# A change to a kernel

A Trainium2 kernel in Tile. Each change is traced through the code before it is run; then its result is given, and at the end why.

## The inputs

From the reference program:

~~~python
kernel_name = 'mk_conv_preact_d2_conv_nhwc128_a2a4be'
~~~

The reference program's inputs, by name, type and shape:

~~~text
x: float32 [1, 256, 256, 128]
L0_conv_ln_scale: float32 [128]
L0_conv_ln_bias: float32 [128]
L0_conv_Wq: float32 [128, 128]
L0_conv_Wk: float32 [128, 128]
L0_conv_Wv: float32 [128, 128]
L0_conv_Wb: float32 [128, 4]
L0_conv_Wg: float32 [128, 128]
L0_conv_Wo: float32 [128, 128]
L1_conv_w_in: float32 [512, 128]
L1_conv_conv_w: float32 [256, 1, 3, 3]
L1_conv_conv_b: float32 [256]
L1_conv_x_proj_w: float32 [4, 40, 256]
L1_conv_dt_w: float32 [4, 256, 8]
L1_conv_dt_b: float32 [4, 256]
L1_conv_A_logs: float32 [1024, 16]
L1_conv_Ds: float32 [1024]
L1_conv_ln_w: float32 [256]
L1_conv_ln_b: float32 [256]
L1_conv_w_out: float32 [128, 256]
~~~

## The kernel

This version passes the check below. Parts that the changes do not touch are left out, as marked.

~~~python
import math
from contextlib import ExitStack
import numpy as np
import concourse.bass as bass
import concourse.tile as tile
from concourse import mybir
from concourse._compat import with_exitstack
F32 = mybir.dt.float32
AF = mybir.ActivationFunctionType
ALU = mybir.AluOpType
AX = mybir.AxisListType
PSUM = bass.MemoryType.PSUM
ds = bass.ds
P = 128
N = 256
NT = N * N
C = 128
H, HD = 4, 32
DI = 256
NH = DI // P
DS = 16
DR = 8
KD = 4
T = 512
BLK = 2048
NB = NT // BLK
SPB = BLK // T
EPS = 1e-5
def bcast(ap, axis, shape):
    return ap.unsqueeze(axis).to_broadcast(shape)
class Consts:
    pass
def load_consts(tc, pool, io):
    nc = tc.nc
    c = Consts()
    c.ident = pool.tile([P, P], F32, name="ident")
    nc.sync.dma_start(out=c.ident, in_=io["c_ident"])
    c.group = pool.tile([P, P], F32, name="group")
    nc.sync.dma_start(out=c.group, in_=io["c_group"])
    c.eps = pool.tile([P, 1], F32, name="eps")
    nc.vector.memset(c.eps, EPS)
# ... lines 42 to 44 left out
def finish_group_stats(tc, pool, psum, c, stats, gn):
    nc = tc.nc
    mv = pool.tile([P, 2], F32, name="mv")
    nc.vector.bn_aggr(mv, stats)
    ps = psum.tile([P, 2], F32, name="gps")
    nc.tensor.matmul(ps[:, 0:1], c.group, mv[:, 0:1], start=True, stop=True)
    nc.vector.tensor_copy(gn[:, 0:1], ps[:, 0:1])
    d = pool.tile([P, 1], F32, name="d")
    nc.vector.tensor_tensor(d, mv[:, 0:1], gn[:, 0:1], ALU.subtract)
    t = pool.tile([P, 1], F32, name="t")
    nc.vector.scalar_tensor_tensor(t, d, d, mv[:, 1:2], ALU.mult, ALU.add)
    ps2 = psum.tile([P, 2], F32, name="gps")
    nc.tensor.matmul(ps2[:, 0:1], c.group, t, start=True, stop=True)
    sd = pool.tile([P, 1], F32, name="sd")
    nc.scalar.activation(sd, ps2[:, 0:1], AF.Sqrt, bias=c.eps)
    nc.vector.reciprocal(gn[:, 1:2], sd)
def group_stats(tc, io, c):
    nc = tc.nc
    x = io["x"].rearrange("b h w c -> (b h w) c")
    with tc.tile_pool(name="a_sb", bufs=3) as sb, tc.tile_pool(name="a_st", bufs=1) as one, tc.tile_pool(
        name="a_ps", bufs=3, space=PSUM
    ) as psum, tc.tile_pool(name="a_ps1", bufs=1, space=PSUM) as psum1:
        stats = one.tile([P, NT // T, 6], F32, name="stats")
        for b in range(NB):
            xb = sb.tile([P, BLK // P, C], F32, name="xb")
            nc.sync.dma_start(out=xb, in_=x[b * BLK : (b + 1) * BLK, :].rearrange("(j p) c -> p j c", p=P))
            xt = sb.tile([P, BLK], F32, name="xt")
            for s in range(SPB):
                ps = psum.tile([P, T], F32, name="ps")
                for j in range(T // P):
                    nc.tensor.transpose(ps[:, j * P : (j + 1) * P], xb[:, s * (T // P) + j, :], c.ident)
                nc.scalar.copy(xt[:, s * T : (s + 1) * T], ps)
                nc.vector.bn_stats(stats[:, b * SPB + s, :], xt[:, s * T : (s + 1) * T])
            nc.scalar.dma_start(out=io["xT"][:, b * BLK : (b + 1) * BLK], in_=xt)
        finish_group_stats(tc, one, psum1, c, stats.rearrange("p a b -> p (a b)"), c.gn1)
def pair_norm(tc, io, c):
    nc = tc.nc
    with tc.tile_pool(name="b_w", bufs=1) as wp, tc.tile_pool(name="b_sb", bufs=2) as sb, tc.tile_pool(
        name="b_ps", bufs=2, space=PSUM
    ) as psum:
        center = wp.tile([P, P], F32, name="center")
        nc.sync.dma_start(out=center, in_=io["c_center"])
        mean = wp.tile([P, P], F32, name="mean")
        nc.sync.dma_start(out=mean, in_=io["c_mean"])
        wb = wp.tile([P, H], F32, name="wb")
        nc.sync.dma_start(out=wb, in_=io["Wb"])
        lns = wp.tile([P, 2], F32, name="lns")
        nc.sync.dma_start(out=lns[:, 0:1], in_=io["ln_scale"].unsqueeze(1))
        nc.sync.dma_start(out=lns[:, 1:2], in_=io["ln_bias"].unsqueeze(1))
        for b in range(NB):
            cols = slice(b * BLK, (b + 1) * BLK)
            xt = sb.tile([P, BLK], F32, name="xt")
            nc.sync.dma_start(out=xt, in_=io["xT"][:, cols])
            xg = sb.tile([P, BLK], F32, name="xg")
            nc.vector.tensor_scalar(xg, xt, c.gn1[:, 0:1], c.gn1[:, 1:2], ALU.subtract, ALU.mult)
            zn = sb.tile([P, BLK], F32, name="zn")
            bi = sb.tile([H, BLK], F32, name="bi")
            for s in range(SPB):
                cs = slice(s * T, (s + 1) * T)
                cen = psum.tile([P, T], F32, name="cen")
                nc.tensor.matmul(cen, center, xg[:, cs], start=True, stop=True)
                sq = sb.tile([P, T], F32, name="sq")
                nc.scalar.activation(sq, cen, AF.Square)
                var = psum.tile([P, T], F32, name="var")
                nc.tensor.matmul(var, mean, sq, start=True, stop=True)
                sd = sb.tile([P, T], F32, name="sd")
                nc.scalar.activation(sd, var, AF.Sqrt, bias=c.eps)
                rs = sb.tile([P, T], F32, name="rs")
                nc.vector.reciprocal(rs, sd)
                zr = sb.tile([P, T], F32, name="zr")
                nc.vector.tensor_tensor(zr, cen, rs, ALU.mult)
                nc.gpsimd.tensor_scalar(zn[:, cs], zr, lns[:, 0:1], lns[:, 1:2], ALU.mult, ALU.add)
                pb = psum.tile([H, T], F32, name="pb")
                nc.tensor.matmul(pb, wb, zn[:, cs], start=True, stop=True)
                nc.scalar.copy(bi[:, cs], pb)
            nc.sync.dma_start(out=io["znT"][:, cols], in_=zn)
            nc.scalar.dma_start(out=io["bias"][:, cols], in_=bi)
def attention(tc, io, c):
    nc = tc.nc
    NJ = N // P
    with tc.tile_pool(name="c_w", bufs=1) as wp, tc.tile_pool(name="c_io", bufs=2) as iop, tc.tile_pool(
        name="c_sb", bufs=2
    ) as sb, tc.tile_pool(name="c_a", bufs=3) as ap, tc.tile_pool(
        name="c_pj", bufs=2, space=PSUM
    ) as pj, tc.tile_pool(name="c_sc", bufs=3, space=PSUM) as pscore, tc.tile_pool(
        name="c_tp", bufs=2, space=PSUM
    ) as ptr, tc.tile_pool(name="c_o", bufs=1, space=PSUM) as po:
        w = {}
        for name in ("Wq", "Wk", "Wv", "Wg", "Wo"):
            w[name] = wp.tile([P, P], F32, name=name)
            nc.sync.dma_start(out=w[name], in_=io[name])
        hmask = wp.tile([P, H], F32, name="hmask")
        nc.sync.dma_start(out=hmask, in_=io["c_hmask"])
        bias = wp.tile([P, NJ, H, N], F32, name="bias")
        for jt in range(NJ):
            for h in range(H):
                nc.sync.dma_start(
                    out=bias[:, jt, h, :],
                    in_=io["bias"][h].rearrange("(t j k) -> t j k", t=NJ, k=N)[jt],
                )
        with tc.For_i(0, NB, 1, name="rows") as it:
            zt = iop.tile([P, BLK], F32, name="zt")
            nc.sync.dma_start(out=zt, in_=io["znT"][:, ds(it * BLK, BLK)])
            xt = iop.tile([P, BLK], F32, name="xt")
            nc.sync.dma_start(out=xt, in_=io["xT"][:, ds(it * BLK, BLK)])
            gate = iop.tile([P, BLK], F32, name="gate")
            for s in range(SPB):
                cs = slice(s * T, (s + 1) * T)
                pg = pj.tile([P, T], F32, name="pj")
                nc.tensor.matmul(pg, w["Wg"], zt[:, cs], start=True, stop=True)
                nc.scalar.activation(gate[:, cs], pg, AF.Sigmoid)
            x1 = iop.tile([P, BLK], F32, name="x1")
            st = iop.tile([P, SPB, 6], F32, name="st")
            def project(s):
                cs = slice(s * T, (s + 1) * T)
                pq = pj.tile([P, T], F32, name="pj")
                nc.tensor.matmul(pq, w["Wq"], zt[:, cs], start=True, stop=True)
                qm = sb.tile([P, H, T], F32, name="qm")
                for h in range(H):
                    nc.scalar.activation(qm[:, h, :], pq, AF.Copy, scale=hmask[:, h : h + 1])
                pk = pj.tile([P, T], F32, name="pj")
                nc.tensor.matmul(pk, w["Wk"], zt[:, cs], start=True, stop=True)
                kt = sb.tile([P, T], F32, name="kt")
# ... lines 168 to 173 left out
                v = sb.tile([P, T // P, P], F32, name="v")
                nc.vector.tensor_copy(v, pv)
                return qm, kt, v
            def scores(qkv, r, jt):
                qm, kt, _ = qkv
                q0 = r * N + jt * P
                sc = ap.tile([P, H, N], F32, name="sc")
                for hh in range(H // 2):
                    ps = pscore.tile([P, 2, N], F32, name="ps")
                    for h in range(2):
                        nc.tensor.matmul(
                            ps[:, h, :],
                            qm[:, hh * 2 + h, q0 : q0 + P],
                            kt[:, r * N : (r + 1) * N],
# ... lines 188 to 190 left out
                    nc.vector.tensor_tensor(
                        sc[:, hh * 2 : hh * 2 + 2, :], ps, bias[:, jt, hh * 2 : hh * 2 + 2, :], ALU.add
                    )
                nm = ap.tile([P, H], F32, name="nm")
                nc.vector.tensor_reduce(nm, sc, AX.X, ALU.max, negate=True)
                ex = ap.tile([P, H, N], F32, name="ex")
                sm = ap.tile([P, H], F32, name="sm")
                for h in range(H):
                    nc.scalar.activation(
                        ex[:, h, :], sc[:, h, :], AF.Exp, bias=nm[:, h : h + 1], accum_out=sm[:, h : h + 1]
                    )
                rs = ap.tile([P, H], F32, name="rs")
                nc.vector.reciprocal(rs, sm)
                an = ap.tile([P, H, N], F32, name="an")
                nc.gpsimd.tensor_tensor(an, ex, bcast(rs, 2, [P, H, N]), ALU.mult)
                return an
            def turn(an, at, jt):
                for hh in range(H // 2):
                    tp = ptr.tile([P, 2, NJ, P], F32, name="tp")
                    for h in range(2):
                        for k in range(NJ):
                            nc.tensor.transpose(
                                tp[:, h, k, :], an[:, hh * 2 + h, k * P : (k + 1) * P], c.ident
                            )
                    nc.vector.tensor_copy(at[:, hh * 2 : hh * 2 + 2, :, jt * P : (jt + 1) * P], tp)
            def values(qkv, at, go, s, r):
                v = qkv[2]
                pso = po.tile([P, N], F32, name="pso")
                for h in range(H):
                    hs = slice(h * HD, (h + 1) * HD)
                    for k in range(NJ):
                        nc.tensor.matmul(
                            pso[hs, :], v[:, r * NJ + k, hs], at[:, h, k, :], start=(k == 0), stop=(k == NJ - 1)
                        )
                g0 = s * T + r * N
                nc.vector.tensor_tensor(go[:, r * N : (r + 1) * N], pso, gate[:, g0 : g0 + N], ALU.mult)
            def residual(go, s):
                cs = slice(s * T, (s + 1) * T)
                pw = pj.tile([P, T], F32, name="pj")
                nc.tensor.matmul(pw, w["Wo"], go, start=True, stop=True)
                nc.vector.tensor_tensor(x1[:, cs], pw, xt[:, cs], ALU.add)
                nc.vector.bn_stats(st[:, s, :], x1[:, cs])
            units = [(s, r, jt) for s in range(SPB) for r in range(T // N) for jt in range(NJ)]
            qkvs, ats, gos, ans = {}, {}, {}, {}
            def begin(u):
                s, r, jt = u
                if r == 0 and jt == 0:
                    qkvs[s] = project(s)
                ans[u] = scores(qkvs[s], r, jt)
            begin(units[0])
            for n, u in enumerate(units):
                if n + 1 < len(units):
                    begin(units[n + 1])
                s, r, jt = u
                if jt == 0:
                    ats[s, r] = sb.tile([P, H, NJ, N], F32, name="at")
                if r == 0 and jt == 0:
                    gos[s] = sb.tile([P, T], F32, name="go")
                turn(ans.pop(u), ats[s, r], jt)
                if jt == NJ - 1:
                    values(qkvs[s], ats.pop((s, r)), gos[s], s, r)
                    if r == T // N - 1:
                        residual(gos.pop(s), s)
            nc.sync.dma_start(out=io["x1T"][:, ds(it * BLK, BLK)], in_=x1)
            nc.sync.dma_start(out=io["stats2"][:, ds(it * SPB * 6, SPB * 6)], in_=st.rearrange("p a b -> p (a b)"))
    with tc.tile_pool(name="c_st", bufs=1) as one, tc.tile_pool(name="c_ps", bufs=1, space=PSUM) as psum1:
        stats = one.tile([P, NT // T * 6], F32, name="stats")
        nc.sync.dma_start(out=stats, in_=io["stats2"])
        finish_group_stats(tc, one, psum1, c, stats, c.gn2)
def conv(tc, io, c):
    nc = tc.nc
    R = 8
    with tc.tile_pool(name="d_w", bufs=1) as wp, tc.tile_pool(name="d_in", bufs=2) as inp, tc.tile_pool(
        name="d_sb", bufs=3
    ) as sb, tc.tile_pool(name="d_ps", bufs=4, space=PSUM) as psum:
        win = wp.tile([P, DI], F32, name="win")
        nc.sync.dma_start(out=win, in_=io["w_inT"][:, 0:DI])
        w9 = wp.tile([P, 9, DI], F32, name="w9")
        nc.sync.dma_start(
            out=w9.rearrange("p t d -> p (t d)"), in_=io["conv_wT"].rearrange("t d -> (t d)").partition_broadcast(P)
        )
        nc.vector.tensor_tensor(w9, w9, bcast(win, 1, [P, 9, DI]), ALU.mult)
        cb = wp.tile([P, NH], F32, name="cb")
        nc.sync.dma_start(out=cb, in_=io["conv_b"].rearrange("(h p) -> p h", p=P))
        for b in range(N // R):
            lo, hi = max(b * R - 1, 0), min(b * R + R + 1, N)
            off = lo - (b * R - 1)
            raw = inp.tile([P, R + 2, N], F32, name="raw")
            rows = hi - lo
            nc.sync.dma_start(
                out=raw[:, off : off + rows, :].rearrange("p r w -> p (r w)"), in_=io["x1T"][:, lo * N : hi * N]
            )
            pad = inp.tile([P, R + 2, N + 2], F32, name="pad")
            nc.gpsimd.memset(pad[:, :, 0:1], 0.0)
            nc.gpsimd.memset(pad[:, :, N + 1 : N + 2], 0.0)
            if off:
                nc.gpsimd.memset(pad[:, 0, :], 0.0)
            if off + rows < R + 2:
                nc.gpsimd.memset(pad[:, R + 1, :], 0.0)
            nc.vector.tensor_scalar(
                pad[:, off : off + rows, 1 : N + 1],
                raw[:, off : off + rows, :],
                c.gn2[:, 0:1],
                c.gn2[:, 1:2],
                ALU.subtract,
                ALU.mult,
            )
            for h in range(NH):
                xc = sb.tile([P, R * N], F32, name="xc")
                for q in range(R * N // T):
                    ps = psum.tile([P, T], F32, name="ps")
                    rr = T // N
                    for t in range(9):
                        dy, dx = divmod(t, 3)
                        nc.tensor.matmul(
                            ps.rearrange("p (r w) -> p r w", w=N),
                            w9[:, t, h * P : (h + 1) * P],
                            pad[:, q * rr + dy : q * rr + dy + rr, dx : dx + N],
                            start=(t == 0),
                            stop=(t == 8),
                        )
                    sg = sb.tile([P, T], F32, name="sg")
                    nc.scalar.activation(sg, ps, AF.Sigmoid, bias=cb[:, h : h + 1])
                    nc.vector.scalar_tensor_tensor(
                        xc[:, q * T : (q + 1) * T], ps, cb[:, h : h + 1], sg, ALU.add, ALU.mult
                    )
                nc.scalar.dma_start(out=io["xc"][h, :, b * R * N : (b + 1) * R * N], in_=xc)
def swap(tc, io, src, dst):
    nc = tc.nc
    B = 128
    Q = 16
    s = io[src].rearrange("t p (h w) -> t p h w", w=N)
    d = io[dst].rearrange("t p (w h) -> t p w h", h=N)
    with tc.tile_pool(name=f"s_{dst}", bufs=1) as sb:
        for t in range(NH):
            for i in range(N // B):
                for j in range(N // B):
                    a = sb.tile([P, B, B], F32, name="a")
                    for q in range(0, B, B // 4):
                        nc.sync.dma_start(
                            out=a[:, q : q + B // 4, :],
                            in_=s[t, :, i * B + q : i * B + q + B // 4, j * B : (j + 1) * B],
                        )
                    o = sb.tile([P, B, B], F32, name="o")
                    for n, q in enumerate(range(0, B, Q)):
                        to, of = o[:, q : q + Q, :], a[:, :, q : q + Q].rearrange("p h w -> p w h")
                        if n % 2:
                            nc.scalar.copy(to, of)
                        else:
                            nc.vector.tensor_copy(to, of)
# ... lines 341 to 478 stand in the diff
        nc.sync.dma_start(out=wo, in_=io["w_outT"].rearrange("(h p) c -> p h c", p=P))
# ... lines 480 to 536 stand in the diff
    "znT": (C, NT),
    "bias": (H, NT),
    "x1T": (C, NT),
# ... lines 540 to 549 stand in the diff
    const = ctx.enter_context(tc.tile_pool(name="const", bufs=1))
    c = load_consts(tc, const, io)
    group_stats(tc, io, c)
    pair_norm(tc, io, c)
    attention(tc, io, c)
# ... lines 555 to 561 stand in the diff
    eye = np.eye(P, dtype=f)
    return {
        "c_ident": eye,
# ... lines 565 to 571 stand in the diff
    a = {"x": inputs["x"]}
    for n in ("ln_scale", "ln_bias", "Wq", "Wk", "Wv", "Wb", "Wg", "Wo"):
        a[n] = inputs["L0_conv_" + n]
    for n in ("conv_b", "dt_b", "A_logs", "Ds", "ln_w", "ln_b"):
        a[n] = inputs["L1_conv_" + n]
    a["w_inT"] = inputs["L1_conv_w_in"].T
    a["w_outT"] = inputs["L1_conv_w_out"].T
    a["conv_wT"] = inputs["L1_conv_conv_w"].reshape(DI, 9).T
    a["x_projT"] = inputs["L1_conv_x_proj_w"].transpose(2, 0, 1)
    a["dt_wT"] = inputs["L1_conv_dt_w"].transpose(2, 0, 1)
    return {n: np.ascontiguousarray(v) for n, v in a.items()}
def kernel(**inputs):
    import concourse.bacc as bacc
    from concourse.bass_utils import run_bass_kernel_spmd
    nc = bacc.Bacc("TRN2", target_bir_lowering=False, num_devices=1)
    arrays, io = {}, {}
    for name, a in {**layout({k: np.asarray(v) for k, v in inputs.items()}), **shape_constants()}.items():
        arrays[f"in_{name}"] = a
        io[name] = nc.dram_tensor(f"in_{name}", a.shape, mybir.dt.from_np(a.dtype), kind="ExternalInput").ap()
    for name, shape in SCRATCH.items():
        io[name] = nc.dram_tensor(f"mid_{name}", shape, F32, kind="Internal").ap()
    io["out"] = nc.dram_tensor("out_0", (1, N, N, C), F32, kind="ExternalOutput").ap()
    with tile.TileContext(nc) as tc:
        build(tc, io)
    r = run_bass_kernel_spmd(nc, [arrays], core_ids=[0])
    return r.results[0]["out_0"]
~~~

## The check

Each version is built for the chip and then run in the instruction-level simulator with its race detector on. The run must end, and the outputs must be finite and agree with the reference within bounds. A version can fail by a data race, a semaphore race, a deadlock, NaN or inf, wrong values, a read of memory that it has not written, or a refusal by the build. The simulator fills memory that was never written with NaN and refuses most reads of bytes that still belong to an earlier tile. Tile gives a tile its slot at its first write; tiles of one tag take their slots in the order in which the code first writes them, while other ready work may be reordered; a deadlock over slots is found when the kernel is built.

## Change 1, to the kernel above

~~~diff
--- before.py
+++ after.py
@@ -341,138 +341,282 @@
                         nc.scalar.dma_start(
                             out=d[t, :, j * B + q : j * B + q + Q, i * B : (i + 1) * B], in_=to
                         )
+def turned(nc, c, out, in_, start, stop):
+    nc.tensor.matmul(out, in_, c.ident, is_transpose=True, start=start, stop=stop, skip_group_check=True)
 def scans(tc, io, c):
     nc = tc.nc
-    IT = 8192
-    SUB = IT // T
-    HS = DS // 2
-    with tc.tile_pool(name="e_w", bufs=1) as wp, tc.tile_pool(name="e_in", bufs=3) as inp, tc.tile_pool(
-        name="e_pro", bufs=1
-    ) as pro, tc.tile_pool(name="e_2", bufs=2) as sb, tc.tile_pool(name="e_3", bufs=3) as sb3, tc.tile_pool(
-        name="e_mm", bufs=1, space=PSUM
-    ) as pmm, tc.tile_pool(name="e_c", bufs=2, space=PSUM) as pc, tc.tile_pool(
-        name="e_a", bufs=3, space=PSUM
-    ) as pa, tc.tile_pool(name="e_y", bufs=1, space=PSUM) as py:
-        xp = wp.tile([P, NH, KD, P], F32, name="xp")
-        nc.gpsimd.memset(xp, 0.0)
+    TB = 1024
+    NJ = TB // P
+    IT = min(8 * TB, NT)
+    SUB = IT // TB
+    WIDE = (1, 5, 9, 13)
+    R0 = DR + 2 * DS
+    with tc.tile_pool(name="e_w", bufs=1) as wp, tc.tile_pool(name="e_1", bufs=1) as sb1, tc.tile_pool(
+        name="e_2", bufs=2
+    ) as sb2, tc.tile_pool(name="e_4", bufs=4) as sb4, tc.tile_pool(
+        name="e_mm", bufs=2, space=PSUM
+    ) as pmm, tc.tile_pool(name="e_y", bufs=1, space=PSUM) as py:
+        xp = wp.tile([P, NH, KD, R0], F32, name="xp")
+        for h in range(NH):
+            nc.sync.dma_start(out=xp[:, h], in_=io["x_projT"][h * P : (h + 1) * P])
         dtw = wp.tile([P, KD, DI], F32, name="dtw")
-        nc.gpsimd.memset(dtw, 0.0)
-        for h in range(NH):
-            nc.sync.dma_start(out=xp[:, h, :, 0 : DR + 2 * DS], in_=io["x_projT"][h * P : (h + 1) * P])
         nc.sync.dma_start(out=dtw[0:DR], in_=io["dt_wT"])
-        pick = wp.tile([P, DS, P], F32, name="pick")
-        nc.vector.tensor_copy(pick, bcast(c.ident[:, DR + DS : DR + 2 * DS], 2, [P, DS, P]))
         dtb = wp.tile([P, KD, NH], F32, name="dtb")
         nc.sync.dma_start(out=dtb, in_=io["dt_b"].rearrange("k (h p) -> p k h", p=P))
-        al = wp.tile([P, KD * NH, DS], F32, name="al")
-        nc.sync.dma_start(out=al, in_=io["A_logs"].rearrange("(g p) n -> p g n", p=P))
-        ae = wp.tile([P, KD * NH, DS], F32, name="ae")
-        nc.scalar.activation(ae, al, AF.Exp)
         A = wp.tile([P, KD * NH, DS], F32, name="A")
-        nc.vector.tensor_scalar(A, ae, -1.0, None, ALU.mult)
+        nc.sync.dma_start(out=A, in_=io["A_logs"].rearrange("(g p) n -> p g n", p=P))
+        nc.scalar.activation(A, A, AF.Exp)
+        nc.vector.tensor_scalar(A, A, -1.0, None, ALU.mult)
         dsk = wp.tile([P, KD, NH], F32, name="dsk")
         nc.sync.dma_start(out=dsk, in_=io["Ds"].rearrange("(k h p) -> p k h", p=P, h=NH))
+        skip = wp.tile([P, NH], F32, name="skip")
+        nc.vector.tensor_reduce(skip, dsk.rearrange("p k h -> p h k"), AX.X, ALU.add)
         state = wp.tile([P, DS, NH], F32, name="state")
         for k in (0, 2, 1, 3):
-            src = io["xc" if k % 2 == 0 else "xcT"].rearrange("h p t -> p h t")
-            dst = io["y" if k % 2 == 0 else "yT"].rearrange("h p t -> p h t")
+            across = k % 2 == 1
             back = k >= 2
+            src = io["xcT" if across else "xc"].rearrange("h p t -> p h t")
             nc.vector.memset(state, 0.0)
             with tc.For_i(0, NT // IT, 1, name=f"scan{k}") as it:
-                def where(n):
+                def where(b):
                     if back:
-                        return ds(NT - T * (n + 1) - it * IT, T)
-                    return ds(it * IT + n * T, T)
-                def prologue(n):
-                    xs = inp.tile([P, NH, T], F32, name="xs")
-                    nc.sync.dma_start(out=xs, in_=src[:, :, where(n)])
-                    yo = None
+                        return ds(NT - TB * (b + 1) - it * IT, TB)
+                    return ds(it * IT + b * TB, TB)
+                def rows(b):
+                    if not across:
+                        return io["y"][where(b), :].rearrange("(j p) c -> p j c", p=P)
+                    G, W = N // P, TB // N
+                    w0 = (N - W * (b + 1) - it * (IT // N)) if back else (it * (IT // N) + W * b)
+                    y = io["y"].rearrange("(g p w) c -> p g w c", p=P, w=N)
+                    return y[:, :, ds(w0, W), :].rearrange("p g w c -> p g (w c)")
+                def slot(j):
+                    G, W = N // P, TB // N
+                    return (j % G) * W + j // G if across else j
+                class Block:
+                    pass
+                def begin(b):
+                    B = blocks[b] = Block()
+                    xs = B.xs = sb2.tile([P, NH, TB], F32, name="xs")
+                    nc.sync.dma_start(out=xs, in_=src[:, :, where(b)])
+                    yield
+                    pd = pmm.tile([P, TB], F32, name="mm")
+                    for q in range(0, TB, T):
+                        for h in range(NH):
+                            nc.tensor.matmul(
+                                pd[0:R0, q : q + T], xp[:, h, k, :], xs[:, h, q : q + T], start=(h == 0), stop=(h == NH - 1)
+                            )
+                    yield
+                    xd = sb2.tile([P, TB], F32, name="xd")
+                    nc.scalar.copy(xd[0:R0], pd[0:R0])
+                    B.xb = io["xb"][b]
+                    nc.sync.dma_start(out=B.xb, in_=xd[DR:R0, :])
+                    yield
+                    pus = []
+                    for h in range(NH):
+                        pu = pmm.tile([P, TB], F32, name="mm")
+                        for q in range(0, TB, T):
+                            nc.tensor.matmul(
+                                pu[:, q : q + T], dtw[0:DR, k, h * P : (h + 1) * P], xd[0:DR, q : q + T], start=True, stop=True
+                            )
+                        pus.append(pu)
+                    yield
+                    delta = B.delta = sb2.tile([P, NH, TB], F32, name="delta")
+                    e = sb1.tile([P, NH, TB], F32, name="e")
+                    for h in range(NH):
+                        nc.scalar.activation(e[:, h, :], pus[h], AF.Abs, bias=dtb[:, k, h : h + 1])
+                        nc.scalar.activation(delta[:, h, :], pus[h], AF.Relu, bias=dtb[:, k, h : h + 1])
+                    dx = B.dx = sb2.tile([P, NH, TB], F32, name="dx")
+                    yield
+                    lws = []
+                    for h in range(NH + 1):
+                        if h < NH:
+                            nc.scalar.activation(e[:, h, :], e[:, h, :], AF.Exp, scale=-1.0)
+                            lw = sb1.tile([P, TB], F32, name=f"lw{h}")
+                            nc.scalar.activation(lw, e[:, h, :], AF.Ln, bias=1.0)
+                            lws.append(lw)
+                        if h > 0:
+                            eh, lw, dh = e[:, h - 1, :], lws[h - 1], delta[:, h - 1, :]
+                            wm = sb1.tile([P, TB], F32, name="wm")
+                            nc.vector.tensor_scalar(wm, eh, 1.0, 1.0, ALU.add, ALU.subtract)
+                            nc.vector.tensor_tensor(eh, eh, wm, ALU.subtract)
+                            nc.gpsimd.tensor_tensor(lw, lw, eh, ALU.add)
+                            nc.gpsimd.tensor_tensor(dh, dh, lw, ALU.add)
+                            nc.gpsimd.tensor_tensor(dx[:, h - 1, :], dh, xs[:, h - 1, :], ALU.mult)
+                        yield
+                    dxt = B.dxt = sb2.tile([P, NJ, DI], F32, name="dxt")
+                    def turn_dx(i):
+                        pt = pmm.tile([P, NJ // 2, DI], F32, name="mm")
+                        for j in range(NJ // 2):
+                            for h in range(NH):
+                                nc.tensor.transpose(
+                                    pt[:, j, h * P : (h + 1) * P], dx[:, h, (i + j) * P : (i + j + 1) * P], c.ident
+                                )
+                        return pt
+                    pb = pmm.tile([P, NJ, P], F32, name="mm")
+                    for j in range(NJ):
+                        nc.tensor.transpose(pb[:, j, 0:R0], xd[0:R0, j * P : (j + 1) * P], c.ident[0:R0, 0:R0])
+                    pt = turn_dx(0)
+                    yield
+                    bt = B.bt = sb2.tile([P, NJ, DS], F32, name="bt")
+                    nc.scalar.copy(bt, pb[:, :, DR : DR + DS])
+                    nc.scalar.copy(dxt[:, 0 : NJ // 2, :], pt)
+                    yield
+                    pt = turn_dx(NJ // 2)
+                    yield
+                    nc.scalar.copy(dxt[:, NJ // 2 : NJ, :], pt)
+                    yield
+                PIECES = {(0, 0), (0, 1), (1, 0), (4, 1), (5, 0), (5, 1), (6, 0), (6, 1), (8, 1), (9, 0), (12, 1), (13, 0)}
+                blocks, begun = {}, {}
+                def advance(b):
+                    if b < SUB:
+                        if b not in begun:
+                            begun[b] = begin(b)
+                        next(begun[b])
+                steps = [(b, m) for b in range(SUB) for m in range(DS)]
+                wide, bus, das, d1s, hss = {}, {}, {}, {}, {}
+                def fetch(i):
+                    if i >= len(steps):
+                        return
+                    b, m = steps[i]
+                    B = blocks[b]
+                    cc = sb4.tile([P, TB], F32, name="cc")
+                    nc.sync.dma_start(out=cc, in_=B.xb[DS + m : DS + m + 1, :].partition_broadcast(P))
+                    bb = None
+                    if m in WIDE:
+                        bb = sb2.tile([P, TB], F32, name="bb")
+                        nc.sync.dma_start(out=bb, in_=B.xb[m : m + 1, :].partition_broadcast(P))
+                    wide[i] = cc, bb
+                def scale(i):
+                    if i >= len(steps):
+                        return
+                    b, m = steps[i]
+                    B = blocks[b]
+                    if m in WIDE:
+                        bu = bus[i] = sb1.tile([P, NH, TB], F32, name="bu")
+                        nc.gpsimd.tensor_tensor(bu, B.dx, bcast(wide[i][1], 1, [P, NH, TB]), ALU.mult)
+                    else:
+                        bu = bus[i] = sb2.tile([P, NJ, DI], F32, name="but")
+                        for j in range(NJ):
+                            nc.scalar.activation(bu[:, j, :], B.dxt[:, j, :], AF.Copy, scale=B.bt[:, j, m : m + 1])
+                def decay(u):
+                    i, h = divmod(u, NH)
+                    if i >= len(steps):
+                        return
+                    b, m = steps[i]
+                    da = das[u] = sb4.tile([P, TB], F32, name="da")
+                    nc.scalar.activation(da, blocks[b].delta[:, h, :], AF.Exp, scale=A[:, k * NH + h, m : m + 1])
+                def turn(u):
+                    i, h = divmod(u, NH)
+                    if i >= len(steps):
+                        return
+                    b, m = steps[i]
+                    if m in WIDE:
+                        d1s[u] = bus[i][:, h, :]
+                    else:
+                        d1 = d1s[u] = pmm.tile([P, TB], F32, name="mm")
+                        for j in range(NJ):
+                            nc.tensor.transpose(d1[:, j * P : (j + 1) * P], bus[i][:, j, h * P : (h + 1) * P], c.ident)
+                def recur(u):
+                    i, h = divmod(u, NH)
+                    b, m = steps[i]
+                    if h == 0:
+                        hss[i] = sb4.tile([P, NH, TB], F32, name="hs")
+                    hs = hss[i]
+                    o, d0, d1 = hs[:, h, :], das.pop(u), d1s.pop(u)
                     if back:
-                        yo = inp.tile([P, NH, T], F32, name="yo")
-                        nc.sync.dma_start(out=yo, in_=dst[:, :, where(n)])
-                    pd = pmm.tile([P, T], F32, name="mm")
+                        o, d0, d1 = o[:, ::-1], d0[:, ::-1], d1[:, ::-1]
+                    nc.vector.tensor_tensor_scan(o, d0, d1, state[:, m, h : h + 1], ALU.mult, ALU.add)
+                    if h == NH - 1:
+                        nc.gpsimd.tensor_copy(state[:, m, :], hs[:, :, 0 if back else TB - 1])
+                        e = nc.vector if m in WIDE else nc.gpsimd
+                        e.tensor_tensor(hs, hs, bcast(wide.pop(i)[0], 1, [P, NH, TB]), ALU.mult)
+                PB = T // DI
+                def collect(i, h):
+                    if i < 0:
+                        return
+                    b, m = steps[i]
+                    B = blocks[b]
+                    first = m == 0 and h == 0
+                    if first:
+                        B.py = [py.tile([P, PB, DI], F32, name=f"y{i}") for i in range(NJ // PB)]
+                    hs = hss[i]
+                    for j in range(NJ):
+                        g, r = divmod(slot(j), PB)
+                        turned(
+                            nc,
+                            c,
+                            B.py[g][:, r, h * P : (h + 1) * P],
+                            hs[:, h, j * P : (j + 1) * P],
+                            first and g not in started,
+                            m == DS - 1,
+                        )
+                        if first:
+                            started.add(g)
+                    if first:
+                        started.clear()
+                    if h < NH - 1:
+                        return
+                    hss.pop(i)
+                    if k == 0 and m == 0:
+                        for hh in range(NH):
+                            sk = sb1.tile([P, TB], F32, name="wm")
+                            nc.vector.tensor_scalar(sk, B.xs[:, hh, :], skip[:, hh : hh + 1], None, ALU.mult)
+                            for j in range(NJ):
+                                g, r = divmod(slot(j), PB)
+                                turned(nc, c, B.py[g][:, r, hh * P : (hh + 1) * P], sk[:, j * P : (j + 1) * P], False, False)
+                    if m < DS - 1:
+                        return
+                    if k == 0:
+                        B.y = sb1.tile([P, NJ, DI], F32, name="yb")
+                    for g in range(NJ // PB):
+                        to = B.y[:, g * PB : (g + 1) * PB, :]
+                        if k == 0:
+                            nc.vector.tensor_copy(to, B.py[g])
+                        else:
+                            nc.vector.tensor_tensor(to, to, B.py[g], ALU.add)
+                    nc.sync.dma_start(out=rows(b), in_=as_rows(B.y))
+                started = set()
+                def as_rows(y):
+                    return y.rearrange("p (g w) c -> p g (w c)", g=N // P) if across else y
+                for _ in range(len(PIECES)):
+                    advance(0)
+                for i in range(4):
+                    fetch(i)
+                scale(0)
+                scale(1)
+                decay(0)
+                decay(1)
+                turn(0)
+                for i, (b, m) in enumerate(steps):
                     for h in range(NH):
-                        nc.tensor.matmul(pd, xp[:, h, k, :], xs[:, h, :], start=(h == 0), stop=(h == NH - 1))
-                    xd = sb.tile([P, T], F32, name="xd")
-                    nc.scalar.copy(xd, pd)
-                    nc.sync.dma_start(out=io["xb"][n], in_=xd[DR : DR + DS, :])
-                    bb = []
-                    for q in range(0, DS, HS):
-                        b = sb3.tile([P, HS, T], F32, name="bb")
-                        nc.sync.dma_start(out=b, in_=io["xb"][n, q : q + HS, :].partition_broadcast(P))
-                        bb.append(b)
-                    up = pro.tile([P, NH, T], F32, name="up")
-                    ab = pro.tile([P, NH, T], F32, name="ab")
+                        u = i * NH + h
+                        if h == 0:
+                            fetch(i + 4)
+                            scale(i + 2)
+                        decay(u + 2)
+                        if (m, h) in PIECES:
+                            advance(b + 1)
+                        turn(u + 1)
+                        recur(u)
+                        collect(i - 2, h)
+                    if m == 4 and k != 0:
+                        B = blocks[b]
+                        B.y = sb1.tile([P, NJ, DI], F32, name="yb")
+                        nc.sync.dma_start(out=as_rows(B.y), in_=rows(b))
+                for i in (len(steps) - 2, len(steps) - 1):
                     for h in range(NH):
-                        pu = pmm.tile([P, T], F32, name="mm")
-                        nc.tensor.matmul(pu, dtw[:, k, h * P : (h + 1) * P], xd, start=True, stop=True)
-                        nc.scalar.activation(up[:, h, :], pu, AF.Relu, bias=dtb[:, k, h : h + 1])
-                        nc.scalar.activation(ab[:, h, :], pu, AF.Abs, bias=dtb[:, k, h : h + 1])
-                    e = pro.tile([P, NH, T], F32, name="e")
-                    nc.scalar.activation(e, ab, AF.Exp, scale=-1.0)
-                    lw = pro.tile([P, NH, T], F32, name="lw")
-                    nc.scalar.activation(lw, e, AF.Ln, bias=1.0)
-                    wm = pro.tile([P, NH, T], F32, name="wm")
-                    nc.vector.tensor_scalar(wm, e, 1.0, 1.0, ALU.add, ALU.subtract)
-                    nc.gpsimd.tensor_tensor(e, e, wm, ALU.subtract)
-                    nc.gpsimd.tensor_tensor(lw, lw, e, ALU.add)
-                    delta = sb.tile([P, NH, T], F32, name="delta")
-                    nc.gpsimd.tensor_tensor(delta, lw, up, ALU.add)
-                    dx = sb.tile([P, NH, T], F32, name="dx")
-                    nc.gpsimd.tensor_tensor(dx, delta, xs, ALU.mult)
-                    return xs, yo, xd, bb, delta, dx
-                def recurrence(n, m, pre):
-                    xs, yo, xd, bb, delta, dx = pre
-                    pcc = pc.tile([P, T], F32, name="pcc")
-                    nc.tensor.matmul(pcc, pick[:, m, :], xd, start=True, stop=True)
-                    bu = sb3.tile([P, NH, T], F32, name="bu")
-                    nc.gpsimd.tensor_tensor(bu, dx, bcast(bb[m // HS][:, m % HS, :], 1, [P, NH, T]), ALU.mult)
-                    hs = sb3.tile([P, NH, T], F32, name="hs")
-                    for h in range(NH):
-                        g = k * NH + h
-                        da = pa.tile([P, T], F32, name="da")
-                        nc.scalar.activation(da, delta[:, h, :], AF.Exp, scale=A[:, g, m : m + 1])
-                        o, d0, d1 = hs[:, h, :], da, bu[:, h, :]
-                        if back:
-                            o, d0, d1 = o[:, ::-1], d0[:, ::-1], d1[:, ::-1]
-                        nc.vector.tensor_tensor_scan(o, d0, d1, state[:, m, h : h + 1], ALU.mult, ALU.add)
-                    last = 0 if back else T - 1
-                    nc.gpsimd.tensor_copy(state[:, m, :], hs[:, :, last])
-                    hc = sb3.tile([P, NH, T], F32, name="hc")
-                    nc.vector.tensor_tensor(hc, hs, bcast(pcc, 1, [P, NH, T]), ALU.mult)
-                    return hc
-                pre = prologue(0)
-                for n in range(SUB):
-                    ys = [py.tile([P, T], F32, name=f"y{h}") for h in range(NH)]
-                    nxt, before = None, None
-                    for m in range(DS + 1):
-                        hc = recurrence(n, m, pre) if m < DS else None
-                        if m == DS // 2 and n + 1 < SUB:
-                            nxt = prologue(n + 1)
-                        if before is not None:
-                            for h in range(NH):
-                                nc.tensor.matmul(
-                                    ys[h], c.ident, before[:, h, :], start=(m == 1), stop=(m == DS)
-                                )
-                        before = hc
-                    xs, yo = pre[0], pre[1]
-                    yn = sb.tile([P, NH, T], F32, name="yn")
-                    for h in range(NH):
-                        nc.vector.scalar_tensor_tensor(
-                            yn[:, h, :], xs[:, h, :], dsk[:, k, h : h + 1], ys[h], ALU.mult, ALU.add
-                        )
-                    if back:
-                        nc.gpsimd.tensor_tensor(yn, yn, yo, ALU.add)
-                    nc.sync.dma_start(out=dst[:, :, where(n)], in_=yn)
-                    pre = nxt
+                        collect(i, h)
 def output(tc, io, c):
     nc = tc.nc
     out = io["out"].rearrange("b h w c -> (b h w) c")
-    with tc.tile_pool(name="f_w", bufs=1) as wp, tc.tile_pool(name="f_in", bufs=2) as inp, tc.tile_pool(
+    TB = 1024
+    NJ = TB // P
+    QJ = T // P
+    with tc.tile_pool(name="f_w", bufs=1) as wp, tc.tile_pool(name="f_in", bufs=3) as inp, tc.tile_pool(
         name="f_sb", bufs=2
-    ) as sb, tc.tile_pool(name="f_ps", bufs=2, space=PSUM) as psum:
-        mean = wp.tile([P, P], F32, name="mean")
-        nc.sync.dma_start(out=mean, in_=io["c_mean2"])
+    ) as sb, tc.tile_pool(name="f_ps", bufs=2, space=PSUM) as psum, tc.tile_pool(
+        name="f_po", bufs=1, space=PSUM
+    ) as po:
         wz = wp.tile([P, DI], F32, name="wz")
         nc.sync.dma_start(out=wz, in_=io["w_inT"][:, DI : 2 * DI])
         wo = wp.tile([P, NH, C], F32, name="wo")
@@ -480,57 +624,50 @@
         ln = wp.tile([P, 2, NH], F32, name="ln")
         nc.sync.dma_start(out=ln[:, 0, :], in_=io["ln_w"].rearrange("(h p) -> p h", p=P))
         nc.sync.dma_start(out=ln[:, 1, :], in_=io["ln_b"].rearrange("(h p) -> p h", p=P))
-        for b in range(NB):
-            cols = slice(b * BLK, (b + 1) * BLK)
-            xt = inp.tile([P, BLK], F32, name="xt")
+        for b in range(NT // TB):
+            cols = slice(b * TB, (b + 1) * TB)
+            xt = inp.tile([P, TB], F32, name="xt")
             nc.sync.dma_start(out=xt, in_=io["x1T"][:, cols])
-            y = inp.tile([P, NH, BLK], F32, name="y")
-            nc.sync.dma_start(out=y, in_=io["y"].rearrange("h p t -> p h t")[:, :, cols])
-            y2 = inp.tile([P, NH, BLK], F32, name="y2")
-            nc.sync.dma_start(out=y2, in_=io["yS"].rearrange("h p t -> p h t")[:, :, cols])
-            xn = sb.tile([P, BLK], F32, name="xn")
+            y = inp.tile([P, NJ, DI], F32, name="y")
+            nc.sync.dma_start(out=y, in_=io["y"][cols, :].rearrange("(j p) c -> p j c", p=P))
+            xn = sb.tile([P, TB], F32, name="xn")
             nc.vector.tensor_scalar(xn, xt, c.gn2[:, 0:1], c.gn2[:, 1:2], ALU.subtract, ALU.mult)
-            sd = sb.tile([P, BLK], F32, name="sd")
-            for s in range(SPB):
+            st = sb.tile([P, NJ, 6], F32, name="st")
+            mv = sb.tile([P, NJ, 2], F32, name="mv")
+            for j in range(NJ):
+                nc.vector.bn_stats(st[:, j, :], y[:, j, :])
+                nc.vector.bn_aggr(mv[:, j, :], st[:, j, :])
+            sd = sb.tile([P, NJ], F32, name="sd")
+            nc.scalar.activation(sd, mv[:, :, 1], AF.Sqrt, bias=c.eps)
+            rs = sb.tile([P, NJ], F32, name="rs")
+            nc.vector.reciprocal(rs, sd)
+            for j in range(NJ):
+                nc.vector.tensor_scalar(y[:, j, :], y[:, j, :], mv[:, j, 0:1], rs[:, j : j + 1], ALU.subtract, ALU.mult)
+            ot = sb.tile([P, NJ, C], F32, name="ot")
+            for s in range(TB // T):
                 cs = slice(s * T, (s + 1) * T)
-                nc.gpsimd.tensor_tensor(y[:, :, cs], y[:, :, cs], y2[:, :, cs], ALU.add)
-                mu = psum.tile([P, T], F32, name="mu")
+                yz = sb.tile([P, NH, T], F32, name="yz")
+                z = sb.tile([P, NH, T], F32, name="z")
                 for h in range(NH):
-                    nc.tensor.matmul(mu, mean, y[:, h, cs], start=(h == 0), stop=(h == NH - 1))
-                nc.vector.tensor_tensor(y[:, :, cs], y[:, :, cs], bcast(mu, 1, [P, NH, T]), ALU.subtract)
-                sq = sb.tile([P, NH, T], F32, name="sq")
-                nc.scalar.activation(sq, y[:, :, cs], AF.Square)
-                var = psum.tile([P, T], F32, name="var")
-                for h in range(NH):
-                    nc.tensor.matmul(var, mean, sq[:, h, :], start=(h == 0), stop=(h == NH - 1))
-                nc.scalar.activation(sd[:, cs], var, AF.Sqrt, bias=c.eps)
-            ot = sb.tile([P, BLK // P, C], F32, name="ot")
-            for s in range(SPB):
-                cs = slice(s * T, (s + 1) * T)
-                rs = sb.tile([P, T], F32, name="rs")
-                nc.vector.reciprocal(rs, sd[:, cs])
-                yn = sb.tile([P, NH, T], F32, name="yn")
-                nc.gpsimd.tensor_tensor(yn, y[:, :, cs], bcast(rs, 1, [P, NH, T]), ALU.mult)
-                yz = sb.tile([P, NH, T], F32, name="yz")
-                for h in range(NH):
-                    nc.gpsimd.tensor_scalar(
-                        yn[:, h, :], yn[:, h, :], ln[:, 0, h : h + 1], ln[:, 1, h : h + 1], ALU.mult, ALU.add
-                    )
                     pz = psum.tile([P, T], F32, name="pz")
                     nc.tensor.matmul(pz, wz[:, h * P : (h + 1) * P], xn[:, cs], start=True, stop=True)
-                    sg = sb.tile([P, T], F32, name="sg")
-                    nc.scalar.activation(sg, pz, AF.Sigmoid)
-                    nc.vector.tensor_tensor(sg, sg, pz, ALU.mult)
-                    nc.vector.tensor_tensor(yz[:, h, :], sg, yn[:, h, :], ALU.mult)
-                pt = psum.tile([P, T // P, C], F32, name="pt")
-                for j in range(T // P):
-                    js = slice(j * P, (j + 1) * P)
-                    for h in range(NH):
-                        nc.tensor.matmul(pt[:, j, :], yz[:, h, js], wo[:, h, :], start=(h == 0), stop=False)
-                    nc.tensor.matmul(
-                        pt[:, j, :], xt[:, s * T + j * P : s * T + (j + 1) * P], c.ident, start=False, stop=True
+                    nc.scalar.activation(z[:, h, :], pz, AF.Silu)
+                    pt = psum.tile([P, QJ, P], F32, name="pt")
+                    for j in range(QJ):
+                        nc.tensor.transpose(pt[:, j, :], y[:, s * QJ + j, h * P : (h + 1) * P], c.ident)
+                    nc.scalar.activation(
+                        yz[:, h, :], pt.rearrange("p j t -> p (j t)"), AF.Identity, bias=ln[:, 1, h : h + 1], scale=ln[:, 0, h : h + 1]
                     )
-                nc.scalar.copy(ot[:, s * (T // P) : (s + 1) * (T // P), :], pt)
+                nc.gpsimd.tensor_tensor(yz, yz, z, ALU.mult)
+                pw = po.tile([P, T], F32, name="pw")
+                for h in range(NH):
+                    nc.tensor.matmul(pw, wo[:, h, :], yz[:, h, :], start=(h == 0), stop=(h == NH - 1))
+                r = sb.tile([P, T], F32, name="r")
+                nc.vector.tensor_tensor(r, pw, xt[:, cs], ALU.add)
+                pr = po.tile([P, QJ, C], F32, name="pr")
+                for j in range(QJ):
+                    nc.tensor.transpose(pr[:, j, :], r[:, j * P : (j + 1) * P], c.ident)
+                nc.scalar.copy(ot[:, s * QJ : (s + 1) * QJ, :], pr)
             nc.scalar.dma_start(out=out[cols, :].rearrange("(j p) c -> p j c", p=P), in_=ot)
 SCRATCH = {
     "xT": (C, NT),
@@ -540,10 +677,8 @@
     "stats2": (P, NT // T * 6),
     "xc": (NH, P, NT),
     "xcT": (NH, P, NT),
-    "xb": (16, DS, T),
-    "y": (NH, P, NT),
-    "yT": (NH, P, NT),
-    "yS": (NH, P, NT),
+    "xb": (8, 2 * DS, 1024),
+    "y": (NT, DI),
 }
 @with_exitstack
 def build(ctx: ExitStack, tc: tile.TileContext, io):
@@ -555,7 +690,6 @@
     conv(tc, io, c)
     swap(tc, io, "xc", "xcT")
     scans(tc, io, c)
-    swap(tc, io, "yT", "yS")
     output(tc, io, c)
 def shape_constants():
     f = np.float32
@@ -565,7 +699,6 @@
         "c_group": np.kron(np.eye(32, dtype=f), np.full((4, 4), 0.25, f)),
         "c_center": eye - np.full((P, P), 1.0 / P, f),
         "c_mean": np.full((P, P), 1.0 / P, f),
-        "c_mean2": np.full((P, P), 1.0 / DI, f),
         "c_hmask": np.kron(np.eye(H, dtype=f), np.full((HD, 1), 1.0 / math.sqrt(HD), f)),
     }
 def layout(inputs):
~~~

### Trace

**1. The diff, hunk by hunk.**
- `turned`: a matmul with `is_transpose=True`, caller-set start/stop, and `skip_group_check=True`.
- `scans`: T=512 blocks become TB=1024, with 8 blocks per `For_i` trip. Pools are `e_w`, `e_1`, `e_2`, `e_4`, PSUM `e_mm` (2) and `e_y` (1). Preparation of block b+1 is a generator driven by `PIECES`. C rows arrive by broadcast DMA from `xb`. y is summed by transposes into y0..y3 and stored token-major in `y` (NT, DI). The D skip is added once.
- `output`: layer norm by `bn_stats` on tokens, Silu, output projection, residual, transpose back.
- `SCRATCH`: `xb` is (8, 32, 1024), `y` is (NT, DI), `yT` and `yS` go.
- The second `swap` and `c_mean2` go.

**2. PSUM space.** In `scans`, a `mm` tile is 4096 bytes, two banks, times 2 = 4 banks. y0..y3 are [P,2,256], one bank each, so 8 in all. In `output`, pz and pt take 2 each and pw and pr 1 each: 6.

**3. SBUF in scans, in bytes.**
- `e_1`: e 8192, lw0, lw1 and wm 12288, bu 8192, yb 8192 = 36864.
- `e_2`: xs, delta, dx, dxt, but 40960; xd and bb 8192; bt 512; sum 49664, times 2 = 99328.
- `e_4`: cc, da, hs 16384, times 4 = 65536.
- `e_w`: 1280+4096+32+512+32+8+128 = 6088. Constants: about 1044.
- Total 208860. The Trainium skill's SBUF page gives about 208 KiB usable, 212992. Some 4100 bytes remain, and padding a few small tiles to 32 bytes does not use them up.

**4. Does the generator run dry or lag?** Yields: xs, pd, xd, pus, delta, three in the h loop, pb/pt, bt, pt, dxt: 12. `PIECES` has 12 entries. `fetch(i + 4)` enters the next block at m=12, and `B.xb` is set and its DMA issued at (1,0). `scale(i + 2)` enters at m=14, after (13,0) completed dxt. `decay(u + 2)` enters at m=15. Every producer is traced first.

**5. Can `mm` deadlock with two slots?** At (4,1) both pu tiles are taken. d1 of (4,0) is already scanned; d1 of (4,1) is freed by `recur` later in the same step. That scan needs `da`, issued earlier on ScalarE, and nothing behind pu on TensorE. `turn(u + 1)` there is for (5,0), m=5 in `WIDE`, so no `mm` tile is needed, nor for (5,1). At (8,1) pb and pt precede m=9, wide; at (12,1) pt precedes m=13; at (0,1) pd precedes m=1. Each pair is consumed before the next non-wide turn. No cycle.

**6. Other rotations.** `cc(i+4)` waits for the product of step i, which needs no later SP DMA. `but(i+2)` may wait for `turn` of (i,1), a TensorE instruction needing earlier work only. All advance.

**7. PSUM accumulation.** Each y bank has one `start=True`, from `first and g not in started`. For the straight order, j=0,2,4,6 start g0..g3. For the crossed order, slots are 0,4,1,5,2,6,3,7, starting g0, g2, g1, g3. The other column halves find clear bits and overwrite, then accumulate. This is the skill's idiom of `first_mm` once per bank with disjoint columns. Does a transpose add? The PSUM page restricts "never accumulates" to 1- and 2-byte elements and reports that fp32 transposes set the bits. These are F32, so adding is the consistent reading, though not stated outright. The first write of a new y tile follows the DVE evacuation of the last block by Tile's release.

**8. Crossed layout.** Time in `xcT` is w*256+h. Chunk j holds w = w0 + j//2 and h = (j%2)*128+p; slot = (j%2)*4 + j//2. `rows` views y as `(g p w) c`, giving p, g, w. They match. Backward: w0 = 256-4(b+1)-32·it agrees with NT-1024(b+1)-8192·it. The last trip, it=7, b=7, gives 0.

**9. Recurrence and state.** Backward views reverse o, d0 and d1; the last element is column 0. The GpSimd copy of state precedes the in-place multiply in code, so the WAR is tracked. The scan takes only d1 from PSUM, one PSUM input. GpSimd operands are all SBUF. Lane-wise softplus is the former formula.

**10. Skip term.** All four directions multiply the same x at a position, so `skip` = sum over k, added at k=0, is equal. `wm` is reused by sk; its second write waits for TensorE's transposes of the first, which need nothing later on DVE.

**11. Unwritten reads.** `xd[0:R0]` is copied and only rows 0:40 are read; `dtw[0:DR]` likewise. pb writes columns 0:40 and 8:24 are read. xb row m is B, row DS+m is C. k=0 writes all y before k=2 adds to it. The y DRAM traffic lies in Tile's dependency tracking and each loop ends in its barrier.

**12. Output.** `bn_stats` on 256 values gives mean and variance over DI, as `c_mean2` did. The transpose yields [channel, token], so ln scale and bias are per partition. pw is [C, T]; adding xt and transposing back gives [token, C]. `AF.Silu` is new here; the ScalarE page lists it. Whether the simulator evaluates it is not stated by the skill.

**13. Weighing.** No certain fault was found. The riskiest new access is the accumulating transpose into shared y banks, closed by `first and g not in started` with fp32 data. Lesser risks are the 4 KiB SBUF margin and Silu. The forecast is that the version passes.

Verdict before the run: it passes the check (chance of passing: 82 in 100).

### Result

The version passed the check.

## Why change 1 passed

A near version was refused by the build:

~~~text
ValueError: Not enough space for pool "e_4" with 64 kb per partition, max_allocated=0 in MemoryType.SB. There was 63.78125 kb per partition left
  Pool allocated at kernel.py:356
  line 728, in kernel: build(tc, io)
~~~

From that version to this one:

~~~diff
--- before.py
+++ after.py
@@ -560,5 +560,5 @@
                     if k == 0 and m == 0:
                         for hh in range(NH):
-                            sk = sb1.tile([P, TB], F32, name="sk")
+                            sk = sb1.tile([P, TB], F32, name="wm")
                             nc.vector.tensor_scalar(sk, B.xs[:, hh, :], skip[:, hh : hh + 1], None, ALU.mult)
                             for j in range(NJ):
~~~

The version fits, and SBUF space in `scans` is where it could most easily have broken. The rule comes from the message: `e_4` needs 64 kb per partition, namely `cc` 4096, `da` 4096 and `hs` 8192 bytes, times 4 = 65536. The near version had 63.78125 kb left, which is 65312 bytes, so it was short by 224.

The only differing line names the skip tile: `sk = sb1.tile([P, TB], F32, name="sk")` against `name="wm"`. The default tag is the name and `e_1` has one buffer. A name of its own costs 4096 bytes, while `"wm"` shares the slot that `begin` already pays for. That leaves 69408 bytes before `e_4` and 3872 after it.

Sharing is also safe in order. `sk` is written in `collect` for m=0, at step m=2. The next block's `wm` is first written at piece (6, 0), and the second `sk` waits for the transposes that read the first. None of these waits needs later work on VectorE.

The accumulating F32 transposes into `B.py`, with one start per bank, pass in the simulator. Their behaviour on a chip was not run.

The trace in hindsight. Step 3 decided it, by adding up the pools with `sk` counted inside `wm`. Its sum of 208860 recounts correctly, but "Some 4100 bytes remain" is false: the message implies 3872. Padding the small tiles explains about 100 of the difference and the printed lines do not account for the other 160. Step 13 repeats the error as "4 KiB SBUF margin" and ranks it below the transposes, although the near version broke exactly there. Step 10 saw the shared `wm` tag and closed its wait correctly. The pass settles, for the simulator only, the doubts over accumulating transposes in step 7 and `AF.Silu` in step 12.

To carry over. When a change enlarges tiles until a pool set nearly fills SBUF, add up the bytes per tag and check which tiles share a name. One [P, 1024] F32 tile under a name of its own can exceed the limit, and a shared single slot needs its writes and reads traced for a cycle.
